# A change to a kernel

A Trainium2 kernel in Tile. Each change is traced through the code before it is run; then its result is given, and at the end why.

## The reference

~~~python
import numpy as np
import jax
import jax.numpy as jnp
def _softmax(x, axis=-1):
    return jax.nn.softmax(x, axis=axis)
def _gelu(x):
    return jax.nn.gelu(x, approximate=True)
def _silu(x):
    return jax.nn.silu(x)
def _sigmoid(x):
    return jax.nn.sigmoid(x)
def _layernorm(x, axis=-1, eps=1e-05):
    m = jnp.mean(x, axis=axis, keepdims=True)
    v = jnp.var(x, axis=axis, keepdims=True)
    return (x - m) / jnp.sqrt(v + eps)
def _scatter_add(tgt, idx, src, axis=0):
    return tgt.at[idx].add(src)
def _segment_sum(src, seg, n):
    return jax.ops.segment_sum(src, seg, n)
kernel_name = 'mk_seq_preln_d1_jaxref_r2_0b256b'
def setup_inputs(seed: int=0):
    np.random.seed(seed)
    _w = jnp.asarray
    def _L0_attn_setup():
        import jax, jax.numpy as jnp
        import numpy as np
        D_MODEL = 512
        D_STATE = 16
        DT_RANK = 64
        DT_MIN, DT_MAX = (0.001, 0.1)
        def _s6(x, A_log, D, x_proj_w, dt_proj_w, dt_proj_b):
            A = -jnp.exp(A_log)
            xp = jnp.einsum('bld,ed->ble', x, x_proj_w)
            d_rank = xp[..., :DT_RANK]
            Bm = xp[..., DT_RANK:DT_RANK + D_STATE]
            Cm = xp[..., DT_RANK + D_STATE:]
            delta = jax.nn.softplus(jnp.einsum('blr,dr->bld', d_rank, dt_proj_w) + dt_proj_b)
            deltaA = jnp.exp(jnp.einsum('bld,dn->bldn', delta, A))
            deltaB_u = jnp.einsum('bld,bln,bld->bldn', delta, Bm, x)
            def step(h, inp):
                dA_t, dBu_t, C_t = inp
                h = dA_t * h + dBu_t
                y = jnp.einsum('bdn,bn->bd', h, C_t)
                return (h, y)
            b, l, d = x.shape
            h0 = jnp.zeros((b, d, D_STATE), x.dtype)
            _, ys = jax.lax.scan(step, h0, (deltaA.transpose(1, 0, 2, 3), deltaB_u.transpose(1, 0, 2, 3), Cm.transpose(1, 0, 2)))
            y = ys.transpose(1, 0, 2) + x * D
            return y
        key = jax.random.key(seed)
        ks = jax.random.split(key, 6)
        x = jax.random.normal(ks[0], (2, 1024, D_MODEL), jnp.float32)
        A_log = jax.random.normal(ks[1], (D_MODEL, D_STATE), jnp.float32)
        D = jax.random.normal(ks[2], (D_MODEL,), jnp.float32)
        x_proj_w = jax.random.normal(ks[3], (DT_RANK + 2 * D_STATE, D_MODEL), jnp.float32) * D_MODEL ** (-0.5)
        dt_init_std = DT_RANK ** (-0.5)
        dt_proj_w = jax.random.uniform(ks[4], (D_MODEL, DT_RANK), jnp.float32, -dt_init_std, dt_init_std)
        dt = jnp.exp(jax.random.uniform(ks[5], (D_MODEL,), jnp.float32) * (np.log(DT_MAX) - np.log(DT_MIN)) + np.log(DT_MIN))
        dt_proj_b = dt + jnp.log(-jnp.expm1(-dt))
        return {'x': x, 'A_log': A_log, 'D': D, 'x_proj_w': x_proj_w, 'dt_proj_w': dt_proj_w, 'dt_proj_b': dt_proj_b}
    _L0_attn_in = _L0_attn_setup()
    def _L0_ffn_setup():
        import jax, jax.numpy as jnp
        import numpy as np
        B, S, IN, OUT = (4, 4096, 512, 512)
        EPS = 1e-06
        def _xla_quantized_matmul(x2d, weight_q, weight_scale):
            amax = jnp.max(jnp.abs(x2d), axis=-1, keepdims=True)
            x_scale = jnp.maximum(amax, EPS) / 127.0
            x_q = jnp.clip(jnp.round(x2d / x_scale), -128, 127).astype(jnp.int8)
            acc = jax.lax.dot_general(x_q, weight_q, (((1,), (1,)), ((), ())), preferred_element_type=jnp.int32)
            return acc.astype(jnp.float32) * x_scale * weight_scale[None, :]
        key = jax.random.key(seed)
        k1, k2, k3, k4 = jax.random.split(key, 4)
        x = jax.random.normal(k1, (B, S, IN), dtype=jnp.float32)
        weight_q = jax.random.randint(k2, (OUT, IN), -128, 128, dtype=jnp.int32).astype(jnp.int8)
        weight_scale = jax.random.uniform(k3, (OUT,), dtype=jnp.float32, minval=0.001, maxval=0.01)
        bias = jax.random.normal(k4, (OUT,), dtype=jnp.float32) * 0.01
        return {'x': x, 'weight_q': weight_q, 'weight_scale': weight_scale, 'bias': bias}
    _L0_ffn_in = _L0_ffn_setup()
    _d = {'L0_attn_x': _L0_attn_in['x'], 'L0_attn_A_log': _L0_attn_in['A_log'], 'L0_attn_D': _L0_attn_in['D'], 'L0_attn_x_proj_w': _L0_attn_in['x_proj_w'], 'L0_attn_dt_proj_w': _L0_attn_in['dt_proj_w'], 'L0_attn_dt_proj_b': _L0_attn_in['dt_proj_b'], 'L0_ffn_weight_q': _L0_ffn_in['weight_q'], 'L0_ffn_weight_scale': _L0_ffn_in['weight_scale'], 'L0_ffn_bias': _L0_ffn_in['bias']}
    _x0 = _d['L0_attn_x']
    _d['L0_attn_x'] = jax.random.normal(jax.random.fold_in(jax.random.key(seed), 1), (8, 2048, 512), dtype=_x0.dtype)
    del _x0
    return _d
def reference(L0_attn_x, L0_attn_A_log, L0_attn_D, L0_attn_x_proj_w, L0_attn_dt_proj_w, L0_attn_dt_proj_b, L0_ffn_weight_q, L0_ffn_weight_scale, L0_ffn_bias):
    def _L0_attn_ref(x, A_log, D, x_proj_w, dt_proj_w, dt_proj_b):
        import jax, jax.numpy as jnp
        import numpy as np
        D_MODEL = 512
        D_STATE = 16
        DT_RANK = 64
        DT_MIN, DT_MAX = (0.001, 0.1)
        def _s6(x, A_log, D, x_proj_w, dt_proj_w, dt_proj_b):
            A = -jnp.exp(A_log)
            xp = jnp.einsum('bld,ed->ble', x, x_proj_w)
            d_rank = xp[..., :DT_RANK]
            Bm = xp[..., DT_RANK:DT_RANK + D_STATE]
            Cm = xp[..., DT_RANK + D_STATE:]
            delta = jax.nn.softplus(jnp.einsum('blr,dr->bld', d_rank, dt_proj_w) + dt_proj_b)
            deltaA = jnp.exp(jnp.einsum('bld,dn->bldn', delta, A))
            deltaB_u = jnp.einsum('bld,bln,bld->bldn', delta, Bm, x)
            def step(h, inp):
                dA_t, dBu_t, C_t = inp
                h = dA_t * h + dBu_t
                y = jnp.einsum('bdn,bn->bd', h, C_t)
                return (h, y)
            b, l, d = x.shape
            h0 = jnp.zeros((b, d, D_STATE), x.dtype)
            _, ys = jax.lax.scan(step, h0, (deltaA.transpose(1, 0, 2, 3), deltaB_u.transpose(1, 0, 2, 3), Cm.transpose(1, 0, 2)))
            y = ys.transpose(1, 0, 2) + x * D
            return y
        return _s6(x, A_log, D, x_proj_w, dt_proj_w, dt_proj_b)
    def _L0_ffn_ref(x, weight_q, weight_scale, bias):
        import jax, jax.numpy as jnp
        import numpy as np
        B, S, IN, OUT = (4, 4096, 512, 512)
        EPS = 1e-06
        def _xla_quantized_matmul(x2d, weight_q, weight_scale):
            amax = jnp.max(jnp.abs(x2d), axis=-1, keepdims=True)
            x_scale = jnp.maximum(amax, EPS) / 127.0
            x_q = jnp.clip(jnp.round(x2d / x_scale), -128, 127).astype(jnp.int8)
            acc = jax.lax.dot_general(x_q, weight_q, (((1,), (1,)), ((), ())), preferred_element_type=jnp.int32)
            return acc.astype(jnp.float32) * x_scale * weight_scale[None, :]
        orig_shape = x.shape
        x2d = x.reshape(-1, orig_shape[-1])
        out = _xla_quantized_matmul(x2d, weight_q, weight_scale)
        out = out.reshape(*orig_shape[:-1], out.shape[-1])
        out = out + bias
        return out
    x = L0_attn_x
    x = x + _L0_attn_ref(_layernorm(x, axis=-1), L0_attn_A_log, L0_attn_D, L0_attn_x_proj_w, L0_attn_dt_proj_w, L0_attn_dt_proj_b)
    x = x + _L0_ffn_ref(_layernorm(x, axis=-1), L0_ffn_weight_q, L0_ffn_weight_scale, L0_ffn_bias)
    return x
_drawn_inputs = setup_inputs
def setup_inputs(seed=0):
    import zlib
    import numpy as np
    out = dict(_drawn_inputs(seed))
    spreads = {}
    factors = {'L0_ffn_bias': 62.251}
    for name, (base, spread) in spreads.items():
        noise = np.random.default_rng([zlib.crc32(name.encode()), seed]).standard_normal(out[name].shape)
        drawn = base * np.exp(spread * noise) if base else spread * noise
        out[name] = jnp.asarray(drawn.astype(out[name].dtype))
    for name, factor in factors.items():
        out[name] = (out[name] * factor).astype(out[name].dtype)
    return out
~~~

## The kernel

This version passes the check below.

~~~python
from contextlib import ExitStack
import concourse.bass as bass
import concourse.tile as tile
from concourse import mybir
from concourse.bass import ds, ts
from concourse.masks import make_identity
from concourse._compat import with_exitstack
F32 = mybir.dt.float32
BF16 = mybir.dt.bfloat16
I8 = mybir.dt.int8
I32 = mybir.dt.int32
AF = mybir.ActivationFunctionType
ALU = mybir.AluOpType
AX = mybir.AxisListType
P = 128
T = 512
LN_EPS = 1e-05
Q_EPS = 1e-06
ROUND = 12582912.0
@with_exitstack
def kernel_body(
    ctx: ExitStack,
    tc: tile.TileContext,
    x: bass.AP,
    a_log: bass.AP,
    d_skip: bass.AP,
    xproj_t: bass.AP,
    dtproj_t: bass.AP,
    dt_b: bass.AP,
    wq_t: bass.AP,
    w_scale: bass.AP,
    bias: bass.AP,
    out: bass.AP,
):
    nc = tc.nc
    B, L, DM = x.shape
    N = a_log.shape[1]
    R = dtproj_t.shape[0]
    E = xproj_t.shape[1]
    OUT = w_scale.shape[0]
    ND = DM // P
    NT = T // P
    G = 4
    NG = N // G
    NPAIR = N // 2
    CPB = L // T
    NCHUNK = B * CPB
    assert OUT == T == DM
    xf = x.flatten_outer_dims().rearrange("(k c p) d -> k p c d", p=P, c=NT)
    of = out.flatten_outer_dims()
    const = ctx.enter_context(tc.tile_pool(name="const", bufs=1))
    xpool = ctx.enter_context(tc.tile_pool(name="xp", bufs=3))
    chan = ctx.enter_context(tc.tile_pool(name="chan", bufs=6))
    bcp = ctx.enter_context(tc.tile_pool(name="bc", bufs=NG))
    work = ctx.enter_context(tc.tile_pool(name="work", bufs=2))
    small = ctx.enter_context(tc.tile_pool(name="small", bufs=4))
    dram = ctx.enter_context(tc.tile_pool(name="dram", bufs=2, space=bass.MemoryType.DRAM))
    ps_y = ctx.enter_context(tc.tile_pool(name="ps_y", bufs=2, space=bass.MemoryType.PSUM))
    ps_a = ctx.enter_context(tc.tile_pool(name="ps_a", bufs=2, space=bass.MemoryType.PSUM))
    ps_h = ctx.enter_context(tc.tile_pool(name="ps_h", bufs=1, space=bass.MemoryType.PSUM))
    ps_m = ctx.enter_context(tc.tile_pool(name="ps_m", bufs=2, space=bass.MemoryType.PSUM))
    nc.scalar.preload_act_table_set("natural_log_exp_and_others")
    x_tiles = {}
    def load_x(k):
        xt = xpool.tile([P, NT, DM], F32, tag="x", name=f"x_{k}")
        nc.sync.dma_start(out=xt, in_=xf[k])
        x_tiles[k] = xt
    load_x(0)
    xproj_sb = const.tile([P, ND, E], F32, name="xproj_sb")
    nc.scalar.dma_start(out=xproj_sb, in_=xproj_t.rearrange("(c p) e -> p c e", p=P))
    dtproj_sb = const.tile([R, DM], F32, name="dtproj_sb")
    nc.scalar.dma_start(out=dtproj_sb, in_=dtproj_t)
    dtb_sb = const.tile([P, ND], F32, name="dtb_sb")
    nc.scalar.dma_start(out=dtb_sb, in_=dt_b.rearrange("(c p) -> p c", p=P))
    dsk_sb = const.tile([P, ND], F32, name="dsk_sb")
    nc.scalar.dma_start(out=dsk_sb, in_=d_skip.rearrange("(c p) -> p c", p=P))
    alog_sb = const.tile([P, ND, N], F32, name="alog_sb")
    nc.scalar.dma_start(out=alog_sb, in_=a_log.rearrange("(c p) n -> p c n", p=P))
    wq_i32 = const.tile([P, ND, OUT // 4], I32, name="wq_i32")
    nc.scalar.dma_start(out=wq_i32, in_=wq_t.rearrange("(c p) o -> p c o", p=P))
    ws_b = const.tile([P, OUT], F32, name="ws_b")
    nc.scalar.dma_start(out=ws_b, in_=w_scale.partition_broadcast(P))
    bias_b = const.tile([P, OUT], F32, name="bias_b")
    nc.scalar.dma_start(out=bias_b, in_=bias.partition_broadcast(P))
    ident = const.tile([P, P], F32, name="ident")
    make_identity(nc, ident)
    ident_h = const.tile([P, P], BF16, name="ident_h")
    nc.vector.tensor_copy(ident_h, ident)
    nhalf = const.tile([P, NT], F32, name="nhalf")
    nc.gpsimd.memset(nhalf, -0.5)
    a_exp = const.tile([P, ND, N], F32, name="a_exp")
    nc.scalar.activation(a_exp, alog_sb, AF.Exp)
    a_neg = const.tile([P, ND, N], F32, name="a_neg")
    nc.vector.tensor_scalar(a_neg, a_exp, -1.0, None, ALU.mult)
    diag_d = const.tile([P, ND, P], F32, name="diag_d")
    for d in range(ND):
        nc.vector.tensor_scalar(diag_d[:, d, :], ident, dsk_sb[:, d : d + 1], None, ALU.mult)
    wq_sb = const.tile([P, ND, OUT], BF16, name="wq_sb")
    nc.vector.tensor_copy(wq_sb, wq_i32.bitcast(I8))
    state = const.tile([P, ND, N], F32, name="state")
    def layernorm_stats(src, n, name):
        mv = small.tile([P, n, 2], F32, tag=f"mv{n}", name=f"mv_{name}")
        for i in range(n):
            st = small.tile([P, 6], F32, tag="st", name=f"st_{name}_{i}")
            nc.vector.bn_stats(st, src(i))
            nc.vector.bn_aggr(mv[:, i, :], st)
        ve = small.tile([P, n], F32, tag=f"ve{n}", name=f"ve_{name}")
        nc.gpsimd.tensor_scalar(ve, mv[:, :, 1], LN_EPS, None, ALU.add)
        rstd = small.tile([P, n], F32, tag=f"rstd{n}", name=f"rstd_{name}")
        nc.gpsimd.tensor_tensor(rstd, ve, nhalf[:, :n], ALU.pow)
        return mv, rstd
    xn_t, delta, du = {}, {}, {}
    bts, cts = {}, {}
    def prep(k):
        xt = x_tiles[k]
        mv, rstd = layernorm_stats(lambda i: xt[:, i, :], NT, f"a{k}")
        yield
        xn = []
        for i in range(NT):
            t = work.tile([P, DM], F32, tag="xn", bufs=NT, name=f"xn_{k}_{i}")
            nc.vector.tensor_scalar(
                t, xt[:, i, :], mv[:, i, 0:1], rstd[:, i : i + 1], ALU.subtract, ALU.mult
            )
            xn.append(t)
            if i % 2:
                yield
        for d in range(ND):
            pt = ps_m.tile([P, T], F32, tag="ps", name=f"pxn_{k}_{d}")
            for i in range(NT):
                nc.tensor.transpose(pt[:, ts(i, P)], xn[i][:, ts(d, P)], ident)
            t = chan.tile([P, T], F32, tag="xnT", bufs=5, name=f"xnT_{k}_{d}")
            nc.scalar.copy(t, pt)
            xn_t[k, d] = t
            yield
        pp = ps_m.tile([P, T], F32, tag="ps", name=f"pxp_{k}")
        for d in range(ND):
            nc.tensor.matmul(
                pp[:E], lhsT=xproj_sb[:, d, :], rhs=xn_t[k, d], start=(d == 0), stop=(d == ND - 1)
            )
        xp = work.tile([P, T], F32, tag="xproj", name=f"xp_{k}")
        nc.scalar.copy(xp[:E], pp[:E])
        bc = dram.tile([2 * N, T], F32, tag="bc", name=f"bc_{k}")
        nc.sync.dma_start(out=bc, in_=xp[R:E])
        for g in range(NG):
            for at, to, tag in ((0, bts, "b"), (N, cts, "c")):
                t = bcp.tile([P, G, T], F32, tag=tag, name=f"{tag}_{k}_{g}")
                nc.sync.dma_start(out=t, in_=bc[ds(at + g * G, G), :].partition_broadcast(P))
                to[k, g] = t
        yield
        for d in range(ND):
            pd = ps_m.tile([P, T], F32, tag="ps", name=f"pdt_{k}_{d}")
            nc.tensor.matmul(
                pd, lhsT=dtproj_sb[:, ts(d, P)], rhs=xp[:R], start=True, stop=True
            )
            b = dtb_sb[:, d : d + 1]
            e = work.tile([P, T], F32, tag="sp_e", name=f"e_{k}_{d}")
            nc.scalar.activation(e, pd, AF.Abs, bias=b)
            r = work.tile([P, T], F32, tag="sp_r", name=f"r_{k}_{d}")
            nc.scalar.activation(r, pd, AF.Relu, bias=b)
            nc.scalar.activation(e, e, AF.Exp, scale=-1.0)
            w = work.tile([P, T], F32, tag="sp_w", name=f"w_{k}_{d}")
            nc.scalar.activation(w, e, AF.Copy, bias=1.0)
            c = work.tile([P, T], F32, tag="sp_c", bufs=1, name=f"c_{k}_{d}")
            nc.scalar.activation(c, w, AF.Copy, bias=-1.0)
            nc.gpsimd.tensor_tensor(c, e, c, ALU.subtract)
            nc.scalar.activation(w, w, AF.Ln)
            nc.gpsimd.tensor_tensor(w, w, c, ALU.add)
            dl = chan.tile([P, T], F32, tag="delta", name=f"delta_{k}_{d}")
            nc.gpsimd.tensor_tensor(dl, w, r, ALU.add)
            u = chan.tile([P, T], F32, tag="du", name=f"du_{k}_{d}")
            nc.gpsimd.tensor_tensor(u, dl, xn_t[k, d], ALU.mult)
            delta[k, d], du[k, d] = dl, u
            yield
    y_sb = {}
    def post(k):
        xt = x_tiles.pop(k)
        for i in range(NT):
            py = ps_m.tile([P, T], F32, tag="ps", name=f"py_{k}_{i}")
            for d in range(ND):
                nc.tensor.transpose(py[:, ts(d, P)], y_sb[k, d][:, ts(i, P)], ident)
            nc.vector.tensor_tensor(xt[:, i, :], py, xt[:, i, :], ALU.add)
            yield
        for i in range(NT):
            x1 = xt[:, i, :]
            mv, rstd = layernorm_stats(lambda _: x1, 1, f"f{k}_{i}")
            z = work.tile([P, DM], F32, tag="z", name=f"z_{k}_{i}")
            nc.vector.tensor_scalar(z, x1, mv[:, 0, 0:1], rstd, ALU.subtract, ALU.mult)
            nc.gpsimd.tensor_tensor(x1, x1, bias_b, ALU.add)
            yield
            am = small.tile([P, 1], F32, tag="am", name=f"am_{k}_{i}")
            nc.vector.tensor_reduce(am, z, AX.X, ALU.max, apply_absolute_value=True)
            xs = small.tile([P, 1], F32, tag="xs", name=f"xs_{k}_{i}")
            nc.vector.tensor_scalar(xs, am, Q_EPS, 1.0 / 127.0, ALU.max, ALU.mult)
            rs = small.tile([P, 1], F32, tag="rs", name=f"rs_{k}_{i}")
            nc.vector.reciprocal(rs, xs)
            nc.vector.tensor_scalar(z, z, rs, ROUND, ALU.mult, ALU.add)
            nc.vector.tensor_scalar(z, z, ROUND - 128.0, ROUND + 127.0, ALU.max, ALU.min)
            q = work.tile([P, DM], BF16, tag="q", name=f"q_{k}_{i}")
            nc.scalar.activation(q, z, AF.Copy, bias=-ROUND)
            yield
            pq = ps_m.tile([P, ND, P], BF16, tag="ps", name=f"pq_{k}_{i}")
            for d in range(ND):
                nc.tensor.transpose(pq[:, d, :], q[:, ts(d, P)], ident_h)
            qt = work.tile([P, ND, P], BF16, tag="qT", name=f"qT_{k}_{i}")
            nc.scalar.copy(qt, pq)
            po = ps_m.tile([P, OUT], F32, tag="ps", name=f"po_{k}_{i}")
            for d in range(ND):
                nc.tensor.matmul(
                    po, lhsT=qt[:, d, :], rhs=wq_sb[:, d, :], start=(d == 0), stop=(d == ND - 1)
                )
            o = work.tile([P, OUT], F32, tag="o", name=f"o_{k}_{i}")
            nc.vector.scalar_tensor_tensor(o, po, xs, ws_b, ALU.mult, ALU.mult)
            nc.gpsimd.tensor_tensor(o, o, x1, ALU.add)
            nc.sync.dma_start(out=of[ds(k * T + i * P, P), :], in_=o)
            yield
    def scan_unit(k, d, p, py):
        first, last = k % CPB == 0, k % CPB == CPB - 1
        g, j = divmod(2 * p, G)
        dl = delta[k, d]
        da = []
        for i in range(2):
            t = ps_a.tile([P, T], F32, tag="da", name=f"da_{k}_{d}_{p}_{i}")
            n = 2 * p + i
            nc.scalar.activation(t, dl, AF.Exp, scale=a_neg[:, d, n : n + 1])
            da.append(t)
        db = work.tile([P, 2, T], F32, tag="db", name=f"db_{k}_{d}_{p}")
        nc.gpsimd.tensor_tensor(
            db, bts[k, g][:, j : j + 2, :], du[k, d].unsqueeze(1).to_broadcast([P, 2, T]), ALU.mult
        )
        h = ps_h.tile([P, 2, T], F32, tag="h", name=f"h_{k}_{d}_{p}")
        for i in range(2):
            n = 2 * p + i
            nc.vector.tensor_tensor_scan(
                h[:, i, :],
                da[i],
                db[:, i, :],
                0.0 if first else state[:, d, n : n + 1],
                ALU.mult,
                ALU.add,
            )
        if not last:
            nc.vector.tensor_copy(state[:, d, 2 * p : 2 * p + 2], h[:, :, T - 1])
        hc = work.tile([P, 2, T], F32, tag="hc", name=f"hc_{k}_{d}_{p}")
        nc.vector.tensor_tensor(hc, h, cts[k, g][:, j : j + 2, :], ALU.mult)
        for i in range(2):
            nc.tensor.matmul(
                py, lhsT=ident, rhs=hc[:, i, :], start=False, stop=(2 * p + i == N - 1)
            )
    for _ in prep(0):
        pass
    if NCHUNK > 1:
        load_x(1)
    before = iter(())
    for k in range(NCHUNK):
        ahead = prep(k + 1) if k + 1 < NCHUNK else iter(())
        unit = 0
        for d in range(ND):
            py = ps_y.tile([P, T], F32, tag="y", name=f"psy_{k}_{d}")
            nc.tensor.matmul(py, lhsT=diag_d[:, d, :], rhs=xn_t.pop((k, d)), start=True, stop=False)
            for p in range(NPAIR):
                scan_unit(k, d, p, py)
                if next(before, 0) == 0 or unit % 2:
                    next(ahead, 0)
                unit += 1
            t = work.tile([P, T], F32, tag="y", bufs=ND + 1, name=f"y_{k}_{d}")
            nc.scalar.copy(t, py)
            y_sb[k, d] = t
            if d == ND // 2 - 1:
                for _ in before:
                    pass
                if k + 2 < NCHUNK:
                    load_x(k + 2)
        for _ in ahead:
            pass
        before = post(k)
    for _ in before:
        pass
_OUT = "out_0_dram"
def kernel(
    L0_attn_x,
    L0_attn_A_log,
    L0_attn_D,
    L0_attn_x_proj_w,
    L0_attn_dt_proj_w,
    L0_attn_dt_proj_b,
    L0_ffn_weight_q,
    L0_ffn_weight_scale,
    L0_ffn_bias,
):
    import numpy as _np
    import concourse.bacc as _bacc
    from concourse.bass_utils import run_bass_kernel_spmd as _run
    given = {
        "x": _np.asarray(L0_attn_x),
        "a_log": _np.asarray(L0_attn_A_log),
        "d_skip": _np.asarray(L0_attn_D),
        "xproj_t": _np.asarray(L0_attn_x_proj_w).T,
        "dtproj_t": _np.asarray(L0_attn_dt_proj_w).T,
        "dt_b": _np.asarray(L0_attn_dt_proj_b),
        "wq_t": _np.ascontiguousarray(_np.asarray(L0_ffn_weight_q).T).view(_np.int32),
        "w_scale": _np.asarray(L0_ffn_weight_scale),
        "bias": _np.asarray(L0_ffn_bias),
    }
    nc = _bacc.Bacc("TRN2", target_bir_lowering=False, num_devices=1)
    arrays, args = {}, []
    for name, a in given.items():
        a = _np.ascontiguousarray(a)
        arrays[f"in_{name}_dram"] = a
        args.append(
            nc.dram_tensor(
                f"in_{name}_dram", a.shape, mybir.dt.from_np(a.dtype), kind="ExternalInput"
            ).ap()
        )
    shape = given["x"].shape
    args.append(nc.dram_tensor(_OUT, shape, F32, kind="ExternalOutput").ap())
    with tile.TileContext(nc) as tc:
        kernel_body(tc, *args)
    r = _run(nc, [arrays], core_ids=[0])
    return r.results[0][_OUT]
~~~

## The check

Each version is built for the chip and then run in the instruction-level simulator with its race detector on. The run must end, and the outputs must be finite and agree with the reference within bounds. A version can fail by a data race, a semaphore race, a deadlock, NaN or inf, wrong values, a read of memory that it has not written, or a refusal by the build. The simulator fills memory that was never written with NaN and refuses most reads of bytes that still belong to an earlier tile. Tile gives a tile its slot at its first write; tiles of one tag take their slots in the order in which the code first writes them, while other ready work may be reordered; a deadlock over slots is found when the kernel is built.

## Change 1, to the kernel above

~~~diff
--- before.py
+++ after.py
@@ -49,21 +49,20 @@
     xf = x.flatten_outer_dims().rearrange("(k c p) d -> k p c d", p=P, c=NT)
     of = out.flatten_outer_dims()
     const = ctx.enter_context(tc.tile_pool(name="const", bufs=1))
-    xpool = ctx.enter_context(tc.tile_pool(name="xp", bufs=3))
-    chan = ctx.enter_context(tc.tile_pool(name="chan", bufs=6))
-    bcp = ctx.enter_context(tc.tile_pool(name="bc", bufs=NG))
+    xpool = ctx.enter_context(tc.tile_pool(name="xp", bufs=4))
+    chan = ctx.enter_context(tc.tile_pool(name="chan", bufs=2))
+    bcp = ctx.enter_context(tc.tile_pool(name="bc", bufs=4))
     work = ctx.enter_context(tc.tile_pool(name="work", bufs=2))
-    small = ctx.enter_context(tc.tile_pool(name="small", bufs=4))
+    small = ctx.enter_context(tc.tile_pool(name="small", bufs=6))
     dram = ctx.enter_context(tc.tile_pool(name="dram", bufs=2, space=bass.MemoryType.DRAM))
-    ps_y = ctx.enter_context(tc.tile_pool(name="ps_y", bufs=2, space=bass.MemoryType.PSUM))
-    ps_a = ctx.enter_context(tc.tile_pool(name="ps_a", bufs=2, space=bass.MemoryType.PSUM))
-    ps_h = ctx.enter_context(tc.tile_pool(name="ps_h", bufs=1, space=bass.MemoryType.PSUM))
+    ps_y = ctx.enter_context(tc.tile_pool(name="ps_y", bufs=1, space=bass.MemoryType.PSUM))
+    ps_b = ctx.enter_context(tc.tile_pool(name="ps_b", bufs=2, space=bass.MemoryType.PSUM))
     ps_m = ctx.enter_context(tc.tile_pool(name="ps_m", bufs=2, space=bass.MemoryType.PSUM))
-    nc.scalar.preload_act_table_set("natural_log_exp_and_others")
+    pin = tc.keep_in_program_order
     x_tiles = {}
     def load_x(k):
         xt = xpool.tile([P, NT, DM], F32, tag="x", name=f"x_{k}")
-        nc.sync.dma_start(out=xt, in_=xf[k])
+        pin(nc.sync.dma_start(out=xt, in_=xf[k]))
         x_tiles[k] = xt
     load_x(0)
     xproj_sb = const.tile([P, ND, E], F32, name="xproj_sb")
@@ -84,8 +83,6 @@
     nc.scalar.dma_start(out=bias_b, in_=bias.partition_broadcast(P))
     ident = const.tile([P, P], F32, name="ident")
     make_identity(nc, ident)
-    ident_h = const.tile([P, P], BF16, name="ident_h")
-    nc.vector.tensor_copy(ident_h, ident)
     nhalf = const.tile([P, NT], F32, name="nhalf")
     nc.gpsimd.memset(nhalf, -0.5)
     a_exp = const.tile([P, ND, N], F32, name="a_exp")
@@ -97,184 +94,339 @@
         nc.vector.tensor_scalar(diag_d[:, d, :], ident, dsk_sb[:, d : d + 1], None, ALU.mult)
     wq_sb = const.tile([P, ND, OUT], BF16, name="wq_sb")
     nc.vector.tensor_copy(wq_sb, wq_i32.bitcast(I8))
-    state = const.tile([P, ND, N], F32, name="state")
-    def layernorm_stats(src, n, name):
-        mv = small.tile([P, n, 2], F32, tag=f"mv{n}", name=f"mv_{name}")
-        for i in range(n):
-            st = small.tile([P, 6], F32, tag="st", name=f"st_{name}_{i}")
-            nc.vector.bn_stats(st, src(i))
-            nc.vector.bn_aggr(mv[:, i, :], st)
-        ve = small.tile([P, n], F32, tag=f"ve{n}", name=f"ve_{name}")
-        nc.gpsimd.tensor_scalar(ve, mv[:, :, 1], LN_EPS, None, ALU.add)
-        rstd = small.tile([P, n], F32, tag=f"rstd{n}", name=f"rstd_{name}")
-        nc.gpsimd.tensor_tensor(rstd, ve, nhalf[:, :n], ALU.pow)
-        return mv, rstd
-    xn_t, delta, du = {}, {}, {}
-    bts, cts = {}, {}
+    state = [const.tile([P, ND], F32, name=f"state_{n}") for n in range(N)]
+    SLOTS = N * ND
+    xn, xn_t, delta, b_t = {}, {}, {}, {}
+    cts, bcs = {}, {}
+    mvs, nmrs, rstds, zs, xss, rss, qts = {}, {}, {}, {}, {}, {}, {}
+    das, pbs, bts, hs, hcs, ys = {}, {}, {}, {}, {}, {}
+    def stats(key, i, n, src):
+        if i == 0:
+            mvs[key] = small.tile([P, n, 2], F32, tag=f"mv{n}", name=f"mv_{key}")
+        st = small.tile([P, 6], F32, tag="st", name=f"st_{key}_{i}")
+        pin(nc.vector.bn_stats(st, src))
+        pin(nc.vector.bn_aggr(mvs[key][:, i, :], st))
+    def rstd_of(key, n):
+        ve = small.tile([P, n], F32, tag=f"ve{n}", name=f"ve_{key}")
+        pin(nc.gpsimd.tensor_scalar(ve, mvs[key][:, :, 1], LN_EPS, None, ALU.add))
+        rstd = small.tile([P, n], F32, tag=f"rstd{n}", name=f"rstd_{key}")
+        pin(nc.gpsimd.tensor_tensor(rstd, ve, nhalf[:, :n], ALU.pow))
+        rstds[key] = rstd
+    def nmr_of(key, n):
+        nmr = small.tile([P, n], F32, tag=f"nmr{n}", name=f"nmr_{key}")
+        pin(
+            nc.vector.scalar_tensor_tensor(
+                nmr, mvs.pop(key)[:, :, 0], -1.0, rstds[key], ALU.mult, ALU.mult
+            )
+        )
+        nmrs[key] = nmr
+    def misc(name):
+        return ps_m.tile([P, T], F32, tag="ps", name=name)
     def prep(k):
+        key = f"a{k}"
+        st = {}
+        def norm(i):
+            if i == 0:
+                xn[k] = chan.tile([P, NT, DM], F32, tag="xn", name=f"xn_{k}")
+            pin(
+                nc.scalar.activation(
+                    xn[k][:, i, :],
+                    x_tiles[k][:, i, :],
+                    AF.Identity,
+                    bias=nmrs[key][:, i : i + 1],
+                    scale=rstds[key][:, i : i + 1],
+                )
+            )
+        def xnt_pe(d):
+            pt = misc(f"pxn_{k}_{d}")
+            for i in range(NT):
+                pin(nc.tensor.transpose(pt[:, ts(i, P)], xn[k][:, i, ts(d, P)], ident))
+            st["pt", d] = pt
+        def xnt_act(d):
+            t = chan.tile([P, T], F32, tag="xnT", bufs=5, name=f"xnT_{k}_{d}")
+            pin(nc.scalar.copy(t, st.pop(("pt", d))))
+            xn_t[k, d] = t
+        def xp_pe(d):
+            if d == 0:
+                st["pp"] = misc(f"pxp_{k}")
+            pin(
+                nc.tensor.matmul(
+                    st["pp"][:E],
+                    lhsT=xproj_sb[:, d, :],
+                    rhs=xn_t[k, d],
+                    start=(d == 0),
+                    stop=(d == ND - 1),
+                )
+            )
+        def xp_act():
+            xp = work.tile([P, T], F32, tag="xproj", bufs=1, name=f"xp_{k}")
+            pin(nc.scalar.copy(xp[:E], st.pop("pp")[:E]))
+            st["xp"] = xp
+            bc = dram.tile([N, T], F32, tag="bc", name=f"bc_{k}")
+            pin(nc.sync.dma_start(out=bc, in_=xp[R + N : E]))
+            bcs[k] = bc
+        def bt_pe():
+            pt = misc(f"pbt_{k}")
+            for i in range(NT):
+                pin(
+                    nc.tensor.transpose(
+                        pt[:, ds(i * E, E)], st["xp"][:E, ts(i, P)], ident[:E, :E]
+                    )
+                )
+            st["pbt"] = pt
+        def bt_act():
+            t = chan.tile([P, NT, N], F32, tag="BT", name=f"BT_{k}")
+            pin(
+                nc.scalar.copy(
+                    t, st.pop("pbt")[:, : NT * E].rearrange("p (i e) -> p i e", e=E)[:, :, R : R + N]
+                )
+            )
+            b_t[k] = t
+        def dt_pe(d):
+            pd = misc(f"pdt_{k}_{d}")
+            pin(
+                nc.tensor.matmul(
+                    pd, lhsT=dtproj_sb[:, ts(d, P)], rhs=st["xp"][:R], start=True, stop=True
+                )
+            )
+            st["pd", d] = pd
+        def softplus(d):
+            if d == 0:
+                delta[k] = chan.tile([P, ND, T], F32, tag="delta", name=f"delta_{k}")
+            pin(
+                nc.scalar.activation(
+                    delta[k][:, d, :], st.pop(("pd", d)), AF.Softplus, bias=dtb_sb[:, d : d + 1]
+                )
+            )
+        def softpluses():
+            softplus(0)
+            dt_pe(2)
+            softplus(1)
+            dt_pe(3)
+            softplus(2)
+            softplus(3)
+        def dlt_pe(i):
+            pt = misc(f"pdl_{k}_{i}")
+            for d in range(ND):
+                pin(nc.tensor.transpose(pt[:, ts(d, P)], delta[k][:, d, ts(i, P)], ident))
+            st["pdl", i] = pt
+        def du(i):
+            t = xn[k][:, i, :]
+            pin(nc.vector.tensor_tensor(t, st.pop(("pdl", i)), t, ALU.mult))
+        steps = []
+        for i in range(NT):
+            steps.append((i, lambda i=i: stats(key, i, NT, x_tiles[k][:, i, :])))
+        steps.append((3, lambda: rstd_of(key, NT)))
+        steps.append((9, lambda: nmr_of(key, NT)))
+        for i in range(NT):
+            steps.append((10 + i, lambda i=i: norm(i)))
+            steps.append((14 + 2 * i, lambda i=i: xnt_pe(i)))
+            steps.append((15 + 2 * i, lambda i=i: xnt_act(i)))
+            steps.append((22 + i, lambda i=i: xp_pe(i)))
+        steps.append((26, xp_act))
+        steps.append((28, bt_pe))
+        steps.append((29, bt_act))
+        steps.append((30, lambda: dt_pe(0)))
+        steps.append((31, lambda: dt_pe(1)))
+        steps.append((32, softpluses))
+        for i in range(NT):
+            steps.append((35 + 2 * i, lambda i=i: dlt_pe(i)))
+            steps.append((36 + 2 * i, lambda i=i: du(i)))
+        return steps
+    def post(k):
         xt = x_tiles[k]
-        mv, rstd = layernorm_stats(lambda i: xt[:, i, :], NT, f"a{k}")
-        yield
-        xn = []
-        for i in range(NT):
-            t = work.tile([P, DM], F32, tag="xn", bufs=NT, name=f"xn_{k}_{i}")
-            nc.vector.tensor_scalar(
-                t, xt[:, i, :], mv[:, i, 0:1], rstd[:, i : i + 1], ALU.subtract, ALU.mult
-            )
-            xn.append(t)
-            if i % 2:
-                yield
-        for d in range(ND):
-            pt = ps_m.tile([P, T], F32, tag="ps", name=f"pxn_{k}_{d}")
-            for i in range(NT):
-                nc.tensor.transpose(pt[:, ts(i, P)], xn[i][:, ts(d, P)], ident)
-            t = chan.tile([P, T], F32, tag="xnT", bufs=5, name=f"xnT_{k}_{d}")
-            nc.scalar.copy(t, pt)
-            xn_t[k, d] = t
-            yield
-        pp = ps_m.tile([P, T], F32, tag="ps", name=f"pxp_{k}")
-        for d in range(ND):
-            nc.tensor.matmul(
-                pp[:E], lhsT=xproj_sb[:, d, :], rhs=xn_t[k, d], start=(d == 0), stop=(d == ND - 1)
-            )
-        xp = work.tile([P, T], F32, tag="xproj", name=f"xp_{k}")
-        nc.scalar.copy(xp[:E], pp[:E])
-        bc = dram.tile([2 * N, T], F32, tag="bc", name=f"bc_{k}")
-        nc.sync.dma_start(out=bc, in_=xp[R:E])
-        for g in range(NG):
-            for at, to, tag in ((0, bts, "b"), (N, cts, "c")):
-                t = bcp.tile([P, G, T], F32, tag=tag, name=f"{tag}_{k}_{g}")
-                nc.sync.dma_start(out=t, in_=bc[ds(at + g * G, G), :].partition_broadcast(P))
-                to[k, g] = t
-        yield
-        for d in range(ND):
-            pd = ps_m.tile([P, T], F32, tag="ps", name=f"pdt_{k}_{d}")
-            nc.tensor.matmul(
-                pd, lhsT=dtproj_sb[:, ts(d, P)], rhs=xp[:R], start=True, stop=True
-            )
-            b = dtb_sb[:, d : d + 1]
-            e = work.tile([P, T], F32, tag="sp_e", name=f"e_{k}_{d}")
-            nc.scalar.activation(e, pd, AF.Abs, bias=b)
-            r = work.tile([P, T], F32, tag="sp_r", name=f"r_{k}_{d}")
-            nc.scalar.activation(r, pd, AF.Relu, bias=b)
-            nc.scalar.activation(e, e, AF.Exp, scale=-1.0)
-            w = work.tile([P, T], F32, tag="sp_w", name=f"w_{k}_{d}")
-            nc.scalar.activation(w, e, AF.Copy, bias=1.0)
-            c = work.tile([P, T], F32, tag="sp_c", bufs=1, name=f"c_{k}_{d}")
-            nc.scalar.activation(c, w, AF.Copy, bias=-1.0)
-            nc.gpsimd.tensor_tensor(c, e, c, ALU.subtract)
-            nc.scalar.activation(w, w, AF.Ln)
-            nc.gpsimd.tensor_tensor(w, w, c, ALU.add)
-            dl = chan.tile([P, T], F32, tag="delta", name=f"delta_{k}_{d}")
-            nc.gpsimd.tensor_tensor(dl, w, r, ALU.add)
-            u = chan.tile([P, T], F32, tag="du", name=f"du_{k}_{d}")
-            nc.gpsimd.tensor_tensor(u, dl, xn_t[k, d], ALU.mult)
-            delta[k, d], du[k, d] = dl, u
-            yield
-    y_sb = {}
-    def post(k):
-        xt = x_tiles.pop(k)
-        for i in range(NT):
-            py = ps_m.tile([P, T], F32, tag="ps", name=f"py_{k}_{i}")
+        st = {}
+        def residual(i):
+            pin(nc.vector.tensor_tensor(xt[:, i, :], ys.pop((k, i)), xt[:, i, :], ALU.add))
+        def norm(i):
+            key = f"f{k}_{i}"
+            nmr_of(key, 1)
+            z = work.tile([P, DM], F32, tag="z", bufs=4, name=f"z_{k}_{i}")
+            pin(nc.scalar.activation(z, xt[:, i, :], AF.Identity, bias=nmrs.pop(key), scale=rstds.pop(key)))
+            zs[i] = z
+            pin(nc.gpsimd.tensor_tensor(xt[:, i, :], xt[:, i, :], bias_b, ALU.add))
+        def amax(i):
+            am = small.tile([P, 1], F32, tag="am", name=f"am_{k}_{i}")
+            pin(nc.vector.tensor_reduce(am, zs[i], AX.X, ALU.max, apply_absolute_value=True))
+            xs = small.tile([P, 1], F32, tag="xs", name=f"xs_{k}_{i}")
+            pin(nc.vector.tensor_scalar(xs, am, Q_EPS, 1.0 / 127.0, ALU.max, ALU.mult))
+            rs = small.tile([P, 1], F32, tag="rs", name=f"rs_{k}_{i}")
+            pin(nc.vector.reciprocal(rs, xs))
+            xss[i], rss[i] = xs, rs
+        def rnd(i):
+            pin(nc.scalar.activation(zs[i], zs[i], AF.Copy, bias=ROUND, scale=rss.pop(i)))
+        def q_pe(i):
+            pz = misc(f"pz_{k}_{i}")
+            z = zs.pop(i)
             for d in range(ND):
-                nc.tensor.transpose(py[:, ts(d, P)], y_sb[k, d][:, ts(i, P)], ident)
-            nc.vector.tensor_tensor(xt[:, i, :], py, xt[:, i, :], ALU.add)
-            yield
-        for i in range(NT):
-            x1 = xt[:, i, :]
-            mv, rstd = layernorm_stats(lambda _: x1, 1, f"f{k}_{i}")
-            z = work.tile([P, DM], F32, tag="z", name=f"z_{k}_{i}")
-            nc.vector.tensor_scalar(z, x1, mv[:, 0, 0:1], rstd, ALU.subtract, ALU.mult)
-            nc.gpsimd.tensor_tensor(x1, x1, bias_b, ALU.add)
-            yield
-            am = small.tile([P, 1], F32, tag="am", name=f"am_{k}_{i}")
-            nc.vector.tensor_reduce(am, z, AX.X, ALU.max, apply_absolute_value=True)
-            xs = small.tile([P, 1], F32, tag="xs", name=f"xs_{k}_{i}")
-            nc.vector.tensor_scalar(xs, am, Q_EPS, 1.0 / 127.0, ALU.max, ALU.mult)
-            rs = small.tile([P, 1], F32, tag="rs", name=f"rs_{k}_{i}")
-            nc.vector.reciprocal(rs, xs)
-            nc.vector.tensor_scalar(z, z, rs, ROUND, ALU.mult, ALU.add)
-            nc.vector.tensor_scalar(z, z, ROUND - 128.0, ROUND + 127.0, ALU.max, ALU.min)
-            q = work.tile([P, DM], BF16, tag="q", name=f"q_{k}_{i}")
-            nc.scalar.activation(q, z, AF.Copy, bias=-ROUND)
-            yield
-            pq = ps_m.tile([P, ND, P], BF16, tag="ps", name=f"pq_{k}_{i}")
+                pin(nc.tensor.transpose(pz[:, ts(d, P)], z[:, ts(d, P)], ident))
+            st["pz", i] = pz
+        def q_act(i):
+            qt = work.tile([P, ND, P], BF16, tag="qT", name=f"qT_{k}_{i}")
+            pin(
+                nc.scalar.activation(
+                    qt, st.pop(("pz", i)).rearrange("p (d t) -> p d t", t=P), AF.Copy, bias=-ROUND
+                )
+            )
+            qts[i] = qt
+        def o_pe(i):
+            po = misc(f"po_{k}_{i}")
+            qt = qts.pop(i)
             for d in range(ND):
-                nc.tensor.transpose(pq[:, d, :], q[:, ts(d, P)], ident_h)
-            qt = work.tile([P, ND, P], BF16, tag="qT", name=f"qT_{k}_{i}")
-            nc.scalar.copy(qt, pq)
-            po = ps_m.tile([P, OUT], F32, tag="ps", name=f"po_{k}_{i}")
-            for d in range(ND):
-                nc.tensor.matmul(
-                    po, lhsT=qt[:, d, :], rhs=wq_sb[:, d, :], start=(d == 0), stop=(d == ND - 1)
-                )
+                pin(
+                    nc.tensor.matmul(
+                        po, lhsT=qt[:, d, :], rhs=wq_sb[:, d, :], start=(d == 0), stop=(d == ND - 1)
+                    )
+                )
+            st["po", i] = po
+        def o_out(i):
             o = work.tile([P, OUT], F32, tag="o", name=f"o_{k}_{i}")
-            nc.vector.scalar_tensor_tensor(o, po, xs, ws_b, ALU.mult, ALU.mult)
-            nc.gpsimd.tensor_tensor(o, o, x1, ALU.add)
-            nc.sync.dma_start(out=of[ds(k * T + i * P, P), :], in_=o)
-            yield
-    def scan_unit(k, d, p, py):
-        first, last = k % CPB == 0, k % CPB == CPB - 1
-        g, j = divmod(2 * p, G)
-        dl = delta[k, d]
-        da = []
-        for i in range(2):
-            t = ps_a.tile([P, T], F32, tag="da", name=f"da_{k}_{d}_{p}_{i}")
-            n = 2 * p + i
-            nc.scalar.activation(t, dl, AF.Exp, scale=a_neg[:, d, n : n + 1])
-            da.append(t)
-        db = work.tile([P, 2, T], F32, tag="db", name=f"db_{k}_{d}_{p}")
-        nc.gpsimd.tensor_tensor(
-            db, bts[k, g][:, j : j + 2, :], du[k, d].unsqueeze(1).to_broadcast([P, 2, T]), ALU.mult
+            pin(nc.vector.scalar_tensor_tensor(o, st.pop(("po", i)), xss.pop(i), ws_b, ALU.mult, ALU.mult))
+            pin(nc.gpsimd.tensor_tensor(o, o, xt[:, i, :], ALU.add))
+            pin(nc.sync.dma_start(out=of[ds(k * T + i * P, P), :], in_=o))
+        steps = []
+        for i in range(NT):
+            steps.append((5 + i, lambda i=i: residual(i)))
+            steps.append((10 + 2 * i, lambda i=i: stats(f"f{k}_{i}", 0, 1, xt[:, i, :])))
+            steps.append((10 + 2 * i, lambda i=i: rstd_of(f"f{k}_{i}", 1)))
+            steps.append((17 + 2 * i, lambda i=i: norm(i)))
+            steps.append((20 + 2 * i, lambda i=i: amax(i)))
+            steps.append((23 + 2 * i, lambda i=i: rnd(i)))
+            steps.append(((43, 45, 49, 53)[i], lambda i=i: q_pe(i)))
+            steps.append(((44, 46, 50, 54)[i], lambda i=i: q_act(i)))
+            steps.append(((47, 51, 55, 57)[i], lambda i=i: o_pe(i)))
+            steps.append(((48, 52, 56, 58)[i], lambda i=i: o_out(i)))
+        return steps
+    LAST = NCHUNK * N
+    def exp_unit(u):
+        s, d = divmod(u, ND)
+        if s >= LAST:
+            return
+        k, n = divmod(s, N)
+        t = work.tile([P, T], F32, tag="da", bufs=6, name=f"da_{k}_{n}_{d}")
+        pin(nc.scalar.activation(t, delta[k][:, d, :], AF.Exp, scale=a_neg[:, d, n : n + 1]))
+        das[u] = t
+    def bt_piece(s, i):
+        if s >= LAST:
+            return
+        k, n = divmod(s, N)
+        if i == 0:
+            bts[s] = work.tile([P, NT, DM], F32, tag="bT", bufs=3, name=f"bT_{k}_{n}")
+        pin(
+            nc.scalar.activation(
+                bts[s][:, i, :], xn[k][:, i, :], AF.Copy, scale=b_t[k][:, i, n : n + 1]
+            )
         )
-        h = ps_h.tile([P, 2, T], F32, tag="h", name=f"h_{k}_{d}_{p}")
-        for i in range(2):
-            n = 2 * p + i
+    def b_pe(u):
+        s, d = divmod(u, ND)
+        if s >= LAST:
+            return
+        k, n = divmod(s, N)
+        pb = ps_b.tile([P, T], F32, tag="b", name=f"pb_{k}_{n}_{d}")
+        for i in range(NT):
+            pin(nc.tensor.transpose(pb[:, ts(i, P)], bts[s][:, i, ts(d, P)], ident))
+        pbs[u] = pb
+    def scan(u):
+        s, d = divmod(u, ND)
+        k, n = divmod(s, N)
+        if d == 0:
+            hs[s] = work.tile([P, ND, T], F32, tag="h", bufs=3, name=f"h_{k}_{n}")
+        pin(
             nc.vector.tensor_tensor_scan(
-                h[:, i, :],
-                da[i],
-                db[:, i, :],
-                0.0 if first else state[:, d, n : n + 1],
+                hs[s][:, d, :],
+                das.pop(u),
+                pbs.pop(u),
+                0.0 if k % CPB == 0 else state[n][:, d : d + 1],
                 ALU.mult,
                 ALU.add,
             )
-        if not last:
-            nc.vector.tensor_copy(state[:, d, 2 * p : 2 * p + 2], h[:, :, T - 1])
-        hc = work.tile([P, 2, T], F32, tag="hc", name=f"hc_{k}_{d}_{p}")
-        nc.vector.tensor_tensor(hc, h, cts[k, g][:, j : j + 2, :], ALU.mult)
-        for i in range(2):
-            nc.tensor.matmul(
-                py, lhsT=ident, rhs=hc[:, i, :], start=False, stop=(2 * p + i == N - 1)
-            )
-    for _ in prep(0):
-        pass
+        )
+    def load_c(s):
+        if s >= LAST:
+            return
+        k, n = divmod(s, N)
+        t = bcp.tile([P, 2, T], F32, tag="c", name=f"c_{k}_{n}")
+        pin(nc.sync.dma_start(out=t, in_=bcs[k][ds(n, 2), :].partition_broadcast(P)))
+        cts[s // 2] = t
+    def c_mult(s):
+        if s < 0 or s >= LAST:
+            return
+        k, n = divmod(s, N)
+        h = hs.pop(s)
+        if k % CPB != CPB - 1:
+            pin(nc.gpsimd.tensor_copy(state[n], h[:, :, T - 1]))
+        hc = work.tile([P, ND, T], F32, tag="hc", bufs=2, name=f"hc_{k}_{n}")
+        c = cts[s // 2][:, n % 2, :]
+        pin(nc.gpsimd.tensor_tensor(hc, h, c.unsqueeze(1).to_broadcast([P, ND, T]), ALU.mult))
+        hcs[s] = hc
+    def y_pe(s, i):
+        if s < 0 or s >= LAST:
+            return
+        k, n = divmod(s, N)
+        if n == 0:
+            y = ps_y.tile([P, DM], F32, tag=f"y{i}", name=f"y_{k}_{i}")
+            ys[k, i] = y
+            for d in range(ND):
+                pin(
+                    nc.tensor.matmul(
+                        y[:, ts(d, P)],
+                        lhsT=xn_t[k, d][:, ts(i, P)],
+                        rhs=diag_d[:, d, :],
+                        start=(d == 0),
+                        stop=False,
+                        skip_group_check=True,
+                    )
+                )
+        y = ys[k, i]
+        for d in range(ND):
+            pin(
+                nc.tensor.matmul(
+                    y[:, ts(d, P)],
+                    lhsT=hcs[s][:, d, ts(i, P)],
+                    rhs=ident,
+                    is_transpose=True,
+                    start=False,
+                    stop=(n == N - 1 and d == ND - 1),
+                    skip_group_check=True,
+                )
+            )
+    for _, step in sorted(prep(0), key=lambda at: at[0]):
+        step()
     if NCHUNK > 1:
         load_x(1)
-    before = iter(())
-    for k in range(NCHUNK):
-        ahead = prep(k + 1) if k + 1 < NCHUNK else iter(())
-        unit = 0
-        for d in range(ND):
-            py = ps_y.tile([P, T], F32, tag="y", name=f"psy_{k}_{d}")
-            nc.tensor.matmul(py, lhsT=diag_d[:, d, :], rhs=xn_t.pop((k, d)), start=True, stop=False)
-            for p in range(NPAIR):
-                scan_unit(k, d, p, py)
-                if next(before, 0) == 0 or unit % 2:
-                    next(ahead, 0)
-                unit += 1
-            t = work.tile([P, T], F32, tag="y", bufs=ND + 1, name=f"y_{k}_{d}")
-            nc.scalar.copy(t, py)
-            y_sb[k, d] = t
-            if d == ND // 2 - 1:
-                for _ in before:
-                    pass
-                if k + 2 < NCHUNK:
-                    load_x(k + 2)
-        for _ in ahead:
-            pass
-        before = post(k)
-    for _ in before:
-        pass
+    load_c(0)
+    load_c(2)
+    for s in range(2):
+        for i in range(NT):
+            bt_piece(s, i)
+    for u in range(4):
+        exp_unit(u)
+    b_pe(0)
+    for k in range(NCHUNK + 1):
+        todo = [[] for _ in range(SLOTS)]
+        if k > 0:
+            for slot, step in post(k - 1):
+                todo[slot].append(step)
+        if k + 1 < NCHUNK:
+            for slot, step in prep(k + 1):
+                todo[slot].append(step)
+        for slot in range(SLOTS):
+            u = k * SLOTS + slot
+            s, d = divmod(u, ND)
+            if d == 0:
+                c_mult(s - 1)
+                if s % 2 == 0:
+                    load_c(s + 4)
+            if k < NCHUNK:
+                exp_unit(u + 4)
+                bt_piece(s + 2, d)
+                b_pe(u + 1)
+                scan(u)
+            y_pe(s - 2, d)
+            for step in todo[slot]:
+                step()
+        if k + 2 < NCHUNK:
+            load_x(k + 2)
 _OUT = "out_0_dram"
 def kernel(
     L0_attn_x,
~~~

### Trace

1. The diff in order.
 - Pools: `xp` 3 to 4 bufs, `chan` 6 to 2, `bc` to 4, `small` to 6, `ps_y` 1 buf (now four tags `y0..y3`), `ps_b` 2 replaces `ps_a`/`ps_h`, `ps_m` stays 2.
 - `pin = tc.keep_in_program_order` wraps the loop instructions. The activation table preload and `ident_h` go.
 - `state` becomes 16 tiles `[P, ND]`.
 - `prep`/`post` become lists of (slot, step), 64 slots per chunk. Softplus becomes one `AF.Softplus`; delta*xn is formed token-major in place in `xn`.
 - B is applied as a per-token scale on ScalarE and transposed back into `ps_b`; C is multiplied on GpSimd; y accumulates token-major through `is_transpose=True` matmuls.
 - Quantization drops the clip, rounds on ScalarE and transposes F32. A new main loop runs one extra chunk.

2. PSUM. `y0..y3` at one buffer is 4 banks, `b` 2, `ps` 2: 8 of 8. Every tile is at most 512 F32, one bank. It fits exactly.

3. SBUF, bytes per partition.
 - const: 1536+2048+32+32+256+2048+2048+2048+512+32+256+256+2048+4096+512 = 17760.
 - `xp`: 32768. `chan`: xn 16384, xnT 10240, BT 512, delta 16384 = 43520. `c`: 16384.
 - work: xproj 2048, z 8192, qT 2048, o 4096, da 12288, bT 24576, h 24576, hc 16384 = 94208.
 - `small`: 12 tags x 6 x 32 = 2304.
 - Sum 206944, against about 212992 (208 KiB after the DMA scratch). About 6 KB remain.

4. Does the B path compute the old `db`? `bt_pe` transposes `xp[:E]` into 96-wide blocks, 4*96 = 384 columns; `bt_act` takes `R:R+N`, which is B, as `[P, NT, N]`. `du` writes delta.T * xn into `xn[k]` at slots 36..42, after `xnt_pe` read `xn` at 14..20. `bt_piece` scales by B of token and n, and `b_pe` transposes to channel-major. The scan gets `da` in SBUF and `pb` in PSUM, so only one PSUM tensor. The product is delta*x*B.

5. Lookahead across chunks. At chunk k slot 56 (s = 16k+14), `bt_piece(s+2)` reads `xn[k+1]`, finished at slot 42, and `b_t[k+1]`, slot 29. `exp_unit(u+4)` reaches chunk k+1 at slot 60; `delta[k+1]` is written at 32. `load_c(s+4)` reaches it at slot 48; `bcs[k+1]` is issued at 26. For chunk 0, all of `prep(0)` runs first. All names are bound before use. At k = NCHUNK the `s >= LAST` returns and `if k < NCHUNK` guard the tail, while `c_mult(LAST-1)` and `y_pe(LAST-2..)` still run.

6. Slot rotation, in program order.
 - `da`, 6: `exp_unit(u+4)` needs unit u-2, scanned two trips before.
 - `bT`, 3: `bt_piece(s+2,0)` needs s-1, whose last transposes were at unit 4(s-1)+2.
 - `b`, 2: `b_pe(u+1)` needs u-1, scanned.
 - `h`, 3: step s needs s-3, consumed at the start of s-2. `hc`, 2: s-1 needs s-3, read by `y_pe(s-3)` during step s-1, but `c_mult(s-1)` runs at the start of step s, later.
 - `c`, 4: at even s, the pair being loaded is s/2+2 and replaces s/2-2, long read.
 - `xnT`, 5: `xnT(k+1,1)` at slot 17 replaces `xnT(k,0)`, last read by `y_pe` at slots 8..11.
 - `x`, 4: chunk k+2 replaces k-2, finished by `post` during chunk k-1.
 No new first write precedes the release it needs, so no slot cycle appears.

7. `ps`, 2 buffers shared by prep and post. xnT pairs 14/15 .. 20/21; pp 22 to 26; BT 28/29; pd0 30, pd1 31, then `softplus(0)`, `dt_pe(2)`, `softplus(1)`, `dt_pe(3)`; pdl 35/36 .. 41/42; post 43/44, 45/46, 47/48 up to 57/58. At most two are live, and the third write always follows a reader. `qT`: q2 at 50 replaces q0, read by `o_pe(0)` at 47; q3 at 54 replaces q1, read at 51. No deadlock here.

8. y banks. n=15 of chunk k-1 writes `y{i}` at slots 4+i of chunk k; `residual(i)` reads at 5+i; the new `y{i}` starts at 8+i. `ys.pop((k, i))` precedes the rebinding. Order holds.

9. Do the written bits serve the y accumulation? `start=(d == 0)` clears the whole bank; d = 1..3 write disjoint columns with clear bits and overwrite; all 128 partitions are covered. The transposes with `start=False` then find set bits. The Trainium skill's PSUM page says 1- and 2-byte transposes never accumulate, but it confines that to those sizes and says an fp32 transpose set its bits. The operands here are F32, so the general add rule applies. Operand order `lhsT=hc`, `rhs=ident` is `in.T @ identity`, `[t, channel]`. The skill gives no explicit fp32 transpose add measurement; a residual doubt.

10. State. `c_mult` copies `h[:, :, T-1]` to `state[n]` unless the chunk ends a batch; chunk k+1 scans n about 16 steps later, after the copy (n = 15 is copied at the first slot of k+1 and scanned at slots 60..63). `k % CPB == 0` uses 0.0, so no unwritten read. `hs.pop(s)` comes after all four scans of s.

11. Post numerics. mean*(-1)*rstd as bias and rstd as scale is the layernorm. `rnd` computes z*rs + ROUND in one rounding. |z|/xs is at most about 127, so the removed clip never binds. The transposed F32 value minus ROUND is an integer within 127, exact in BF16. `xss` keeps four of six slots from 20 to 58; `mv1`, `rstd1` hold four from 10..16 to 17..23.

12. GpSimd operands include `h`, `c`, `hc`, `xt`, `bias_b`, `o`, `state[n]` and the `small` tiles of `rstd_of`, all SBUF. VectorE: `du`, `residual`, `o_out` and `scan` each take one PSUM input. DMA of `xp[R + N : E]` is partitions 80..96, into `[16, T]`. Legal.

13. `AF.Softplus`: bias is `[P,1]`, input PSUM; the result is the reference's softplus. The Trainium skill does not list it by name among the functions (the list is open), though the build places table loads itself, so dropping the preload costs at most switches. `AF.Copy` with a `[P,1]` scale and immediate bias matches what ACTIVATE accepts.

14. Weighing. No ordering, slot or index fault follows from the printed lines. The riskiest new access is the accumulating `is_transpose=True` write into `y{i}`; F32 operands and the single `start=(d == 0)` close it. Next are `AF.Softplus` and the 6 KB SBUF margin. The forecast is a pass, with wrong values or a build refusal as the remaining risk.

Verdict before the run: it passes the check (chance of passing: 70 in 100).

### Result

The version passed the check. It also gave the right result on a Trainium2 chip.

## Why change 1 passed

A near version produced NaN or inf:

~~~text
NonfiniteError: pxn_0_0_157 has 49152 nan elements, 75%
~~~

From that version to this one:

~~~diff
--- before.py
+++ after.py
@@ -391,5 +391,5 @@
                 )
             )
-    for _, step in prep(0):
+    for _, step in sorted(prep(0), key=lambda at: at[0]):
         step()
     if NCHUNK > 1:
~~~

The easiest place to break is the order of `prep(0)`. `steps` is built per `i`: `norm(i)` at 10 + i, then `xnt_pe(i)` at 14 + 2i. But `xnt_pe(d)` loops over all four token blocks `xn[k][:, i, ts(d, P)]`, so every `norm` must come first. In the main loop `todo[slot].append(step)` restores slot order; for chunk 0 only `sorted(prep(0), key=lambda at: at[0])` does. It runs the norms at 10 to 13 before the first transpose at 14.

The near version iterated `prep(0)` in list order. `xnt_pe(0)` then ran after `norm(0)` alone, with blocks 1 to 3 of `xn` unwritten. Tile orders accesses by the order in which the code issues them, so it cannot make a read wait for a later write. Three of four 128-column blocks of `pxn_0_0` are NaN: 128 × 384 = 49152 of 65536, 75%, exactly the message. The rule is the check's own: memory never written holds NaN. The near version on a chip: not run.

The other risk, adding through F32 `is_transpose=True` writes into `y{i}`, came out right in the simulator and on the chip.

The trace in hindsight. The forecast was right. The space sum (206944 bytes, about 5,900 below about 212,800), the slot rotations and the `ps` pairs recount correctly. Step 5 comes nearest to the deciding place with "all of `prep(0)` runs first", but it never tests the order inside `prep(0)`; the `sorted` line goes unnamed, and step 7 takes slot order for granted. Steps 9 and 13 rested partly on open points. The result settles both for this kernel: F32 transposes with `start=False` add, and `AF.Softplus` builds and gives right values. The 8-bank and SBUF totals fit.

To carry over. When straight code becomes a list of (slot, step) pairs, check every place that runs the list, the prologue included: whether it runs in slot order or in append order, and whether each step that reads all pieces of a tile comes after every step that first writes one.
